# A change to a kernel

A Trainium2 kernel in Tile for eight cores. Each change is traced through the code before it is run; then its result is given, and at the end why.

## The inputs

From the reference program:

~~~python
kernel_name = 'mk_conv_attn_hybrid_d2_conv_nchw128_340f67'
~~~

The reference program's inputs, by name, type and shape, before any split over the cores:

~~~text
x: bfloat16 [8, 128, 64, 64]
L0_conv_W_in: bfloat16 [128, 512]
L0_conv_conv_w: bfloat16 [256, 2]
L0_conv_conv_b: bfloat16 [256]
L0_conv_W_x: bfloat16 [256, 40]
L0_conv_W_dt: bfloat16 [8, 256]
L0_conv_b_dt: bfloat16 [256]
L0_conv_A_log: bfloat16 [256, 16]
L0_conv_D: bfloat16 [256]
L0_conv_W_out: bfloat16 [256, 128]
L0_conv_gn_gamma: bfloat16 [128]
L0_conv_gn_beta: bfloat16 [128]
L1_attn_W1: bfloat16 [256, 16]
L1_attn_b1: bfloat16 [16]
L1_attn_w2: bfloat16 [16, 1]
L1_attn_b2: bfloat16 [1]
L1_ffn_gate_w: bfloat16 [64, 128]
L1_ffn_gate_b: bfloat16 [64]
L1_ffn_weight1: bfloat16 [64, 129, 512]
L1_ffn_weight2: bfloat16 [64, 513, 128]
~~~

## The kernel

This version passes the check below. Parts that the changes do not touch are left out, as marked.

~~~python
import numpy as np
import concourse.bass as bass
import concourse.tile as tile
from concourse import mybir
from concourse.kernels.custom_comms.mesh import (
    tile_mesh_allgather_device,
    tile_mesh_alltoall_device,
)
BF = mybir.dt.bfloat16
F32 = mybir.dt.float32
ALU = mybir.AluOpType
AF = mybir.ActivationFunctionType
GROUPS8 = [list(range(8))]
L = 4096
LN2_50 = 34.657359027997264
# ... lines 16 to 22 left out
def _tables():
    ident = np.eye(128, dtype=np.float32)
    upper = np.triu(np.ones((128, 128), np.float32), 1)
    grp = np.kron(np.eye(4), np.ones((32, 32))).astype(np.float32) / (32.0 * L)
# ... lines 27 to 31 left out
    return ident, upper, grp, signs
class _Act:
# ... lines 34 to 38 left out
    def _after(self, ins, first):
        info = mybir.DependencyInfo(mybir.DependencyClass.NoSync, mybir.DependencyReason.DATA)
        self.tc.add_manual_dep(ins.ins, first.ins.name, info, reason="act table order")
    def activation(self, *args, **kw):
        i = self.sc.activation(*args, **kw)
        if self.load is not None:
            self._after(i, self.load)
        self.since.append(i)
        return i
    def table(self, name):
        load = self.sc.preload_act_table_set(name)
        for i in self.since:
            self._after(load, i)
        if self.load is not None and not self.since:
            self._after(load, self.load)
        self.load, self.since = load, []
def kernel(tc: tile.TileContext, ins: dict, outs: list) -> None:
    nc = tc.nc
    V, G, T = nc.vector, nc.gpsimd, nc.tensor
    S = _Act(tc)
    out = outs[0]
    ident_np, upper_np, grp_np, signs_np = _tables()
    ident_d = nc.inline_tensor(ident_np, name="ident_tab")
    upper_d = nc.inline_tensor(upper_np, name="upper_tab")
    grp_d = nc.inline_tensor(grp_np, name="grp_tab")
    signs_d = nc.inline_tensor(signs_np, name="signs_tab")
    bc_dram = nc.dram_tensor("bc_scratch", [32, 2, 2048], BF)
    with tc.tile_pool(name="outer", bufs=1) as op:
        xt = op.tile([128, L + 2], BF, name="xt")
        o_sb = op.tile([128, L], F32, name="o_sb")
        ident = op.tile([128, 128], F32, name="ident")
        identb = op.tile([128, 128], BF, name="identb")
        upper = op.tile([128, 128], BF, name="upper")
        grp = op.tile([128, 128], F32, name="grp")
# ... lines 73 to 78 stand in the diff
            nc.sync.dma_start(out=xt[:, 2 + 1024 * i : 2 + 1024 * (i + 1)], in_=xin[:, 1024 * i : 1024 * (i + 1)])
        S.dma_start(out=ident[:], in_=ident_d[:, :])
        S.dma_start(out=grp[:], in_=grp_d[:, :])
        G.dma_start(out=identb[:], in_=ident_d[:, :])
        G.dma_start(out=upper[:], in_=upper_d[:, :])
        V.memset(ones16[:], 1.0)
        def col(ap):
            return ap.rearrange("(p o) -> p o", o=1)
        with (
            tc.tile_pool(name="mam", bufs=1) as mp,
            tc.tile_pool(name="mw", bufs=2) as mw,
            tc.tile_pool(name="mw3", bufs=3) as mw3,
            tc.tile_pool(name="bcp", bufs=5) as bcp,
            tc.tile_pool(name="tmpp", bufs=1) as tmpp,
        ):
# ... lines 94 to 109 left out
            S.dma_start(out=win[:], in_=ins["L0_conv_W_in"][:, :])
            S.dma_start(out=cw[:], in_=ins["L0_conv_conv_w"].rearrange("d k -> (d k)").rearrange("(o f) -> o f", o=1).partition_broadcast(128))
            S.dma_start(out=wx[:], in_=ins["L0_conv_W_x"].rearrange("(h p) n -> p h n", p=128))
            S.dma_start(out=wdt[:], in_=ins["L0_conv_W_dt"][:, :])
            S.dma_start(out=wout[:], in_=ins["L0_conv_W_out"].rearrange("(h p) n -> p h n", p=128))
            S.dma_start(out=alogb[:], in_=ins["L0_conv_A_log"].rearrange("(h p) n -> p h n", p=128))
            for i, k in enumerate(("L0_conv_conv_b", "L0_conv_b_dt", "L0_conv_D")):
                for h in range(2):
                    G.dma_start(out=smallb[:, 2 * i + h : 2 * i + h + 1], in_=col(ins[k][128 * h : 128 * (h + 1)]))
            G.dma_start(out=smallb[:, 6:7], in_=col(ins["L0_conv_gn_gamma"][:]))
            G.dma_start(out=smallb[:, 7:8], in_=col(ins["L0_conv_gn_beta"][:]))
            V.tensor_copy(small[:], smallb[:])
            V.tensor_copy(gam[:], small[:, 6:8])
            bdt30 = mp.tile([128, 2], F32, name="bdt30")
            c30 = mp.tile([128, 1], F32, name="c30")
            V.tensor_scalar(bdt30[:], small[:, 2:4], -1.0, 30.0, op0=ALU.mult, op1=ALU.add)
            V.memset(c30[:], 30.0)
            cwv = cw[:].rearrange("p (d k) -> p d k", k=2)
            V.tensor_tensor(w0[:], win[:, 0:256], cwv[:, :, 0], op=ALU.mult)
            V.tensor_tensor(w1[:], win[:, 0:256], cwv[:, :, 1], op=ALU.mult)
            for h in range(2):
# ... lines 131 to 136 stand in the diff
                    for p in range(2):
                        for h in range(2):
                            ps = pps.tile([128, 1024], F32, name="pj")
                            for q in range(2):
                                ks = slice(1024 * half + 512 * q, 1024 * half + 512 * (q + 1))
                                pv = prv[:, ks, 1] if p == 0 else cur[:, ks, 0]
                                T.matmul(ps[:, 512 * q : 512 * q + 512], w1[:, 128 * h : 128 * h + 128], cur[:, ks, p], start=True, stop=False)
                                T.matmul(ps[:, 512 * q : 512 * q + 512], w0[:, 128 * h : 128 * h + 128], pv, start=False, stop=True)
                            S.activation(xh[:, h, p, 1024 * half : 1024 * half + 1024], ps[:], AF.Silu, bias=small[:, h : h + 1])
                    for p in range(2):
                        ps = pps.tile([128, 1024], F32, name="pj")
                        for q in range(2):
                            ks = slice(1024 * half + 512 * q, 1024 * half + 512 * (q + 1))
                            for h in range(2):
                                T.matmul(ps[0:40, 512 * q : 512 * q + 512], wx[:, h, :], xh[:, h, p, ks], start=(h == 0), stop=(h == 1))
                        V.tensor_copy(xd[:, p, 1024 * half : 1024 * half + 1024], ps[0:40, :])
                    hs = slice(1024 * half, 1024 * half + 1024)
                    nc.sync.dma_start(out=bc_dram[:, :, hs], in_=xd[8:40, :, hs])
                for p in range(2):
                    for h in range(2):
                        for half in range(2):
                            ps = pps.tile([128, 1024], F32, name="pj")
                            for q in range(2):
# ... lines 160 to 165 stand in the diff
            with (
                tc.tile_pool(name="psq", bufs=4, space=bass.MemoryType.PSUM) as psq,
                tc.tile_pool(name="psy", bufs=1, space=bass.MemoryType.PSUM) as psy,
            ):
                ch = {}
                it = {}
                def bcast(ap):
                    return ap.unsqueeze(1).to_broadcast([128, 2, 512])
                def prep_mm(c, h, p):
                    d = ch.setdefault(c, {})
                    ks = slice(512 * c, 512 * c + 512)
# ... lines 177 to 184 left out
                    T.matmul(ps[:], wdt[:, 128 * h : 128 * h + 128], xd[0:8, p, ks], start=True, stop=True)
                    S.activation(d["dt"][:, h, p, :], ps[:], AF.Identity, bias=small[:, 2 + h : 3 + h])
                    S.activation(tmp[:, p, :], ps[:], AF.Relu, scale=-1.0, bias=bdt30[:, h : h + 1])
                def prep_act(c, h):
                    tmp = ch[c]["tmp"]
                    S.activation(tmp[:], tmp[:], AF.Exp, scale=-1.0, bias=c30[:])
                    S.activation(tmp[:], tmp[:], AF.Ln, bias=1.0)
                def prep_dt(c, h):
                    d = ch[c]
                    ks = slice(512 * c, 512 * c + 512)
                    V.tensor_tensor(d["dt"][:, h, :, :], d["dt"][:, h, :, :], d["tmp"][:], op=ALU.max)
                    G.tensor_tensor(d["u"][:, h, :, :], d["dt"][:, h, :, :], xh[:, h, :, ks], op=ALU.mult)
                    G.tensor_tensor(d["dts"][:, h, :], d["dt"][:, h, 0, :], d["dt"][:, h, 1, :], op=ALU.add)
                def prep_cb1(c):
                    d = ch[c]
                    ks = slice(512 * c, 512 * c + 512)
# ... lines 201 to 204 left out
                    G.tensor_tensor(cbp[:], bc16[:, 0, :], bc16[:, 1, :], op=ALU.mult)
                def prep_cb2(c):
                    d = ch[c]
                    ps = psq.tile([128, 512], F32, name="q")
                    T.matmul(ps[:], ones16[:], d["cbp"][:], start=True, stop=True)
                    d["wcb"] = wcb = mw.tile([128, 2, 512], BF, name="wcb")
                    for h in range(2):
                        V.tensor_tensor(wcb[:, h, :], ps[:], d["u"][:, h, 0, :], op=ALU.mult)
# ... lines 213 to 225 left out
                def load(i):
                    c, n = divmod(i, 16)
                    ks = slice(512 * c, 512 * c + 512)
                    d = it[i] = {}
                    d["bc"] = bc = bcp.tile([128, 2, 2, 512], BF, name="bc")
                    for z in range(2):
                        nc.sync.dma_start(out=bc[:, z, :, :], in_=bc_dram[16 * z + n : 16 * z + n + 1, :, ks].partition_broadcast(128))
                def exps(i):
# ... lines 234 to 237 left out
                    for h in range(2):
                        S.activation(d["a"][:, h, :, :], k["dt"][:, h, :, :], AF.Exp, scale=aneg[:, h, n : n + 1])
                        S.activation(d["P"][:, h, :], k["dts"][:, h, :], AF.Exp, scale=aneg[:, h, n : n + 1])
                def b_even(i):
                    d, k = it[i], ch[i // 16]
                    d["be"] = mw3.tile([128, 2, 512], BF, name="be")
                    V.tensor_tensor(d["be"][:], k["u"][:, :, 0, :], bcast(d["bc"][:, 0, 0, :]), op=ALU.mult)
                def b_odd(i):
                    d, k = it[i], ch[i // 16]
                    d["bo"] = mw3.tile([128, 2, 512], BF, name="bo")
                    G.tensor_tensor(d["bo"][:], k["u"][:, :, 1, :], bcast(d["bc"][:, 0, 1, :]), op=ALU.mult)
# ... lines 249 to 279 left out
                def ge_op(i):
                    d = it[i]
                    d["ge"] = mw.tile([128, 2, 512], BF, name="ge")
                    V.tensor_tensor(d["ge"][:], d["ca"][:], d["H"][:, :, 0:512], op=ALU.mult)
                def go_op(i):
                    d = it[i]
                    d["go"] = mw.tile([128, 2, 512], BF, name="go")
                    G.tensor_tensor(d["go"][:], d["H"][:, :, 1:513], bcast(d["bc"][:, 1, 1, :]), op=ALU.mult)
                def y_mm(i):
                    c, n = divmod(i, 16)
                    ks = slice(512 * c, 512 * c + 512)
                    d, k = it[i], ch[c]
                    if n == 0:
                        k["ye"] = psy.tile([128, 2, 512], F32, name="ye")
                        k["yo"] = psy.tile([128, 2, 512], F32, name="yo")
                        for h in range(2):
                            T.matmul(k["ye"][:, h, :], diagd[:, h, :], xh[:, h, 0, ks], start=True, stop=False)
                            T.matmul(k["ye"][:, h, :], identb[:], k["wcb"][:, h, :], start=False, stop=False)
                            T.matmul(k["yo"][:, h, :], diagd[:, h, :], xh[:, h, 1, ks], start=True, stop=False)
                    for h in range(2):
                        T.matmul(k["ye"][:, h, :], identb[:], d["ge"][:, h, :], start=False, stop=(n == 15))
                    for h in range(2):
                        T.matmul(k["yo"][:, h, :], identb[:], d["go"][:, h, :], start=False, stop=(n == 15))
                    del it[i]
                def gate(c):
                    k = ch[c]
                    ks = slice(512 * c, 512 * c + 512)
                    k["yg"] = mw.tile([128, 2, 2, 512], BF, name="yg")
                    V.tensor_tensor(k["yg"][:, :, 0, :], k["ye"][:], sz[:, :, 0, ks], op=ALU.mult)
                    V.tensor_tensor(k["yg"][:, :, 1, :], k["yo"][:], sz[:, :, 1, ks], op=ALU.mult)
                def proj(c, p):
                    k = ch[c]
                    ps = psq.tile([128, 512], F32, name="q")
                    for h in range(2):
                        T.matmul(ps[:], wout[:, h, :], k["yg"][:, h, p, :], start=(h == 0), stop=(h == 1))
                    ov = o_sb[:, 1024 * c : 1024 * c + 1024].rearrange("c (k p) -> c p k", p=2)
                    j = 2 * c + p
                    S.activation(ov[:, p, :], ps[:], AF.Identity, accum_out=gstat[:, 0, j : j + 1])
                    sq = mw.tile([128, 512], BF, name="sq")
                    S.activation(sq[:], ps[:], AF.Square, accum_out=gstat[:, 1, j : j + 1])
# ... lines 320 to 323 left out
                E = mybir.EngineType
                with tc.manual_schedule(engines={E.PE, E.DVE, E.Pool, E.Activation}):
# ... lines 326 to 334 left out
                    for i in range(64):
# ... lines 336 to 356 left out
                        if i + 2 < 64:
                            b_even(i + 2)
                        if i > 0:
                            y_mm(i - 1)
                        if n == 2 and c > 0:
                            proj(c - 1, 0)
                        if n == 3 and c > 0:
                            proj(c - 1, 1)
                        if 4 <= n <= 13 and pieces:
                            pieces.pop(0)()
                    y_mm(63)
# ... lines 368 to 387 stand in the diff
                tc.tile_pool(name="aps1", bufs=1, space=bass.MemoryType.PSUM) as nps,
# ... lines 389 to 456 stand in the diff
                        V.bn_aggr(mv[:, k, 0:2], st6[:, k, :])
                    V.tensor_scalar(mv[:, :, 2], mv[:, :, 1], 1e-5, None, op0=ALU.add)
                def rstd(mv):
# ... lines 460 to 467 stand in the diff
                    V.tensor_copy(ttok[:, 4 * c : 4 * c + 4, :], ps[:])
                def f_stat(c):
                    d = fe[c]
                    d["mv"] = aw.tile([128, 4, 4], F32, name="mv")
                    stats(ttok[:, 4 * c : 4 * c + 4, :], d["mv"])
                def f_rstd(c):
                    rstd(fe[c]["mv"])
                def f_xln(c):
                    mv = fe[c]["mv"]
# ... lines 477 to 676 stand in the diff
                first = True
                for e in range(8):
                    for hc in range(4):
                        hs = slice(128 * hc, 128 * hc + 128)
                        T.matmul(ph[:, e, hc, :], fw1[:, e, hs], pool_r[:, :, e], start=first, stop=False, skip_group_check=True)
# ... lines 682 to 688 stand in the diff
                for e in range(8):
                    for hc in range(4):
                        T.matmul(po[:, :, e], fw2[:, e, hc, :], hT[:, e, hc, :], start=first, stop=False, skip_group_check=True)
                        first = False
                    T.matmul(po[:, :, e], fw2b[:, e, :], ones[:], start=False, stop=True, skip_group_check=True)
                o_s = fp.tile([128, 8, 8], BF, name="o_s")
                o_r = fp.tile([128, 8, 8], BF, name="o_r")
                V.tensor_copy(o_s[:], po[:])
                tile_mesh_alltoall_device(tc, o_r[:], o_s[:], replica_groups=GROUPS8)
                psb = fps.tile([64, 128], BF, name="pt")
                T.transpose(psb[:], o_r[:].rearrange("p a b -> p (a b)"), identb[:])
                oe = fp.tile([64, 128], BF, name="oe")
                V.tensor_copy(oe[:], psb[:])
                fin = fp.tile([128, L], BF, name="fin")
                every = fp.tile([128, 8, L], BF, name="every")
                for c in range(8):
                    cs = slice(512 * c, 512 * c + 512)
                    ps = fps.tile([128, 512], F32, name="pf")
                    T.matmul(ps[:], oe[:], psel[:, cs], start=True, stop=True)
                    V.tensor_tensor(fin[:, cs], ps[:], o_sb[:, cs], op=ALU.add)
                tile_mesh_allgather_device(tc, every[:], fin[:], "R p f -> S p R f", replica_groups=GROUPS8)
# ... lines 710 to 712 left out
~~~

## The check

Each version is built for the chip and then run in the instruction-level simulator with its race detector on. The run must end, and the outputs must be finite and agree with the reference within bounds. A version can fail by a data race, a semaphore race, a deadlock, NaN or inf, wrong values, a read of memory that it has not written, or a refusal by the build. The simulator fills memory that was never written with NaN and refuses most reads of bytes that still belong to an earlier tile. Tile gives a tile its slot at its first write; tiles of one tag take their slots in the order in which the code first writes them, while other ready work may be reordered; a deadlock over slots is found when the kernel is built.

## Change 1, to the kernel above

~~~diff
--- before.py
+++ after.py
@@ -73,6 +73,18 @@
         ones16 = op.tile([16, 128], BF, name="ones16")
         gam = op.tile([128, 2], F32, name="gam")
         gstat = op.tile([128, 2, 8], F32, name="gstat")
+        w1t = op.tile([128, 2, 16], BF, name="w1t")
+        w2b = op.tile([16, 1], BF, name="w2b")
+        b1b = op.tile([16, 1], BF, name="b1b")
+        b1f = op.tile([16, 1], F32, name="b1f")
+        b2b = op.tile([128, 1], BF, name="b2b")
+        b2f = op.tile([128, 1], F32, name="b2f")
+        gbb = op.tile([64, 1], BF, name="gbb")
+        gb = op.tile([64, 1], F32, name="gb")
+        gwb = op.tile([64, 128], BF, name="gwb")
+        gwt = op.tile([128, 64], BF, name="gwt")
+        sgn = op.tile([16, 512], BF, name="sgn")
+        coef = op.tile([128, 4], F32, name="coef")
         xin = ins["x"].rearrange("b c h w -> (b c) (h w)")
         V.memset(xt[:, 0:2], 0.0)
         for i in range(4):
@@ -131,6 +143,13 @@
                 V.tensor_scalar(diagd[:, h, :], identb[:], small[:, 4 + h : 5 + h], None, op0=ALU.mult)
             cur = xt[:, 2 : 2 + L].rearrange("c (k p) -> c k p", p=2)
             prv = xt[:, 0:L].rearrange("c (k p) -> c k p", p=2)
+            G.dma_start(out=sgn[:], in_=signs_d[:, :])
+            nc.sync.dma_start(out=w1t[:], in_=ins["L1_attn_W1"].rearrange("(z p) a -> p z a", p=128))
+            nc.sync.dma_start(out=w2b[:], in_=ins["L1_attn_w2"][:, :])
+            nc.sync.dma_start(out=b1b[:], in_=col(ins["L1_attn_b1"][:]))
+            nc.sync.dma_start(out=b2b[:], in_=col(ins["L1_attn_b2"][:]).partition_broadcast(128))
+            nc.sync.dma_start(out=gwb[:], in_=ins["L1_ffn_gate_w"][:, :])
+            nc.sync.dma_start(out=gbb[:], in_=col(ins["L1_ffn_gate_b"][:]))
             S.table("silu_and_others")
             with tc.tile_pool(name="pps", bufs=4, space=bass.MemoryType.PSUM) as pps:
                 for half in range(2):
@@ -160,6 +179,16 @@
                                 ks = slice(1024 * half + 512 * q, 1024 * half + 512 * (q + 1))
                                 T.matmul(ps[:, 512 * q : 512 * q + 512], win[:, 256 + 128 * h : 384 + 128 * h], cur[:, ks, p], start=True, stop=True)
                             S.activation(sz[:, h, p, 1024 * half : 1024 * half + 1024], ps[:], AF.Silu)
+                V.tensor_copy(b1f[:], b1b[:])
+                V.tensor_copy(b2f[:], b2b[:])
+                V.tensor_copy(gb[:], gbb[:])
+                ps = pps.tile([128, 1024], F32, name="pj")
+                for i in range(4):
+                    T.matmul(ps[:, i : i + 1], sgn[:, 128 * i : 128 * i + 128], w2b[:], start=(i == 0), stop=(i == 3), skip_group_check=True)
+                V.tensor_copy(coef[:], ps[:, 0:4])
+                psb = pps.tile([128, 2048], BF, name="pj")
+                T.transpose(psb[:, 0:64], gwb[:], identb[0:64, 0:64])
+                V.tensor_copy(gwt[:], psb[:, 0:64])
             S.table("natural_log_exp_and_others")
             S.activation(aneg[:], alogb[:], AF.Exp)
             V.tensor_scalar(aneg[:], aneg[:], -1.0, None, op0=ALU.mult)
@@ -368,20 +397,19 @@
                     gate(3)
                     proj(3, 0)
                     proj(3, 1)
-        with (
-            tc.tile_pool(name="att", bufs=1) as ap,
-            tc.tile_pool(name="tailp", bufs=1) as tp,
-        ):
+        with tc.tile_pool(name="tailp", bufs=1) as tp:
             lg = tp.tile([64, L], F32, name="lg")
+            cand = tp.tile([64, 64], F32, name="cand")
+            ncm = tp.tile([64, 8], F32, name="ncm")
+            csum = tp.tile([64, 8], F32, name="csum")
             xln2 = tp.tile([128, 32, 128], BF, name="xln2")
-            gwt = tp.tile([128, 64], F32, name="gwt")
-            gb = tp.tile([64, 1], F32, name="gb")
             fw1 = tp.tile([128, 8, 512], BF, name="fw1")
             fw1b = tp.tile([1, 8, 512], BF, name="fw1b")
             fw2 = tp.tile([128, 8, 4, 128], BF, name="fw2")
             fw2b = tp.tile([1, 8, 128], BF, name="fw2b")
             with (
                 tc.tile_pool(name="attb", bufs=1) as bp,
+                tc.tile_pool(name="aw1", bufs=1) as aw1,
                 tc.tile_pool(name="aw", bufs=2) as aw,
                 tc.tile_pool(name="aw3", bufs=3) as aw3,
                 tc.tile_pool(name="aps", bufs=3, space=bass.MemoryType.PSUM) as dps,
@@ -389,68 +417,43 @@
             ):
                 gs = bp.tile([128, 2], F32, name="gs")
                 gsc = bp.tile([128, 8], F32, name="gsc")
-                w1t = bp.tile([128, 2, 16], BF, name="w1t")
-                w2b = bp.tile([16, 1], BF, name="w2b")
-                b1b = bp.tile([16, 1], BF, name="b1b")
-                b1f = bp.tile([16, 1], F32, name="b1f")
-                b2b = bp.tile([128, 1], BF, name="b2b")
-                b2f = bp.tile([128, 1], F32, name="b2f")
-                gbb = bp.tile([64, 1], BF, name="gbb")
-                gwb = bp.tile([64, 128], BF, name="gwb")
-                sgn = bp.tile([16, 512], BF, name="sgn")
-                coef = bp.tile([128, 4], F32, name="coef")
                 Vt = bp.tile([128, 4, L], BF, name="Vt")
                 xln = bp.tile([128, 32, 130], BF, name="xln")
                 ttok = bp.tile([128, 32, 128], F32, name="ttok")
-                G.dma_start(out=sgn[:], in_=signs_d[:, :])
-                nc.sync.dma_start(out=w1t[:], in_=ins["L1_attn_W1"].rearrange("(z p) a -> p z a", p=128))
-                nc.sync.dma_start(out=w2b[:], in_=ins["L1_attn_w2"][:, :])
-                nc.sync.dma_start(out=b1b[:], in_=col(ins["L1_attn_b1"][:]))
-                nc.sync.dma_start(out=b2b[:], in_=col(ins["L1_attn_b2"][:]).partition_broadcast(128))
-                nc.sync.dma_start(out=gwb[:], in_=ins["L1_ffn_gate_w"][:, :])
-                nc.sync.dma_start(out=gbb[:], in_=col(ins["L1_ffn_gate_b"][:]))
                 nc.sync.dma_start(out=fw1[:], in_=ins["L1_ffn_weight1"][:, 0:128, :].rearrange("e d h -> d e h"))
                 nc.sync.dma_start(out=fw1b[:], in_=ins["L1_ffn_weight1"][:, 128:129, :].rearrange("e o h -> o e h"))
                 for e in range(8):
                     nc.sync.dma_start(out=fw2[:, e, :, :], in_=ins["L1_ffn_weight2"][e, 0:512, :].rearrange("(c p) o -> p c o", p=128))
                 nc.sync.dma_start(out=fw2b[:], in_=ins["L1_ffn_weight2"][:, 512:513, :].rearrange("e z o -> z e o"))
-                V.tensor_copy(b1f[:], b1b[:])
-                V.tensor_copy(b2f[:], b2b[:])
-                V.tensor_copy(gb[:], gbb[:])
                 G.memset(xln[:, :, 128:129], 1.0)
-                ps = nps.tile([128, 2, 512], F32, name="av")
-                for i in range(4):
-                    T.matmul(ps[:, 0, i : i + 1], sgn[:, 128 * i : 128 * i + 128], w2b[:], start=(i == 0), stop=(i == 3), skip_group_check=True)
-                V.tensor_copy(coef[:], ps[:, 0, 0:4])
-                psb = nps.tile([128, 512], BF, name="x")
-                T.transpose(psb[:, 0:64], gwb[:], identb[0:64, 0:64])
-                V.tensor_copy(gwt[:], psb[:, 0:64])
-                S.table("natural_log_exp_and_others")
                 V.tensor_reduce(gs[:], gstat[:, :, 0:8], axis=mybir.AxisListType.X, op=ALU.add)
-                ps = nps.tile([128, 2, 512], F32, name="av")
-                T.matmul(ps[:, 0, 0:2], grp[:], gs[:], start=True, stop=True)
-                V.tensor_copy(gsc[:, 0:2], ps[:, 0, 0:2])
+                ps = nps.tile([128, 512], F32, name="x")
+                T.matmul(ps[:, 0:2], grp[:], gs[:], start=True, stop=True)
+                V.tensor_copy(gsc[:, 0:2], ps[:, 0:2])
                 V.tensor_tensor(gsc[:, 2:3], gsc[:, 0:1], gsc[:, 0:1], op=ALU.mult)
                 V.tensor_tensor(gsc[:, 3:4], gsc[:, 1:2], gsc[:, 2:3], op=ALU.subtract)
                 V.tensor_scalar(gsc[:, 3:4], gsc[:, 3:4], 1e-5, None, op0=ALU.add)
                 S.activation(gsc[:, 4:5], gsc[:, 3:4], AF.Ln)
                 S.activation(gsc[:, 4:5], gsc[:, 4:5], AF.Exp, scale=-0.5)
+                S.table("silu_and_others")
                 V.tensor_tensor(gsc[:, 5:6], gsc[:, 4:5], gam[:, 0:1], op=ALU.mult)
                 V.tensor_tensor(gsc[:, 6:7], gsc[:, 0:1], gsc[:, 5:6], op=ALU.mult)
                 V.tensor_tensor(gsc[:, 7:8], gam[:, 1:2], gsc[:, 6:7], op=ALU.subtract)
-                S.table("silu_and_others")
-                for i in range(4):
-                    cs = slice(1024 * i, 1024 * i + 1024)
+                for i in range(8):
+                    cs = slice(512 * i, 512 * i + 512)
                     S.activation(o_sb[:, cs], o_sb[:, cs], AF.Silu, scale=gsc[:, 5:6], bias=gsc[:, 7:8])
                 for i in range(8):
                     cs = slice(512 * i, 512 * i + 512)
-                    (G if i % 2 else V).tensor_tensor(o_sb[:, cs], o_sb[:, cs], xt[:, 2 + 512 * i : 514 + 512 * i], op=ALU.add)
+                    (V if i < 2 else G).tensor_tensor(o_sb[:, cs], o_sb[:, cs], xt[:, 2 + 512 * i : 514 + 512 * i], op=ALU.add)
                 S.table("natural_log_exp_and_others")
-                lnb = bp.tile([128, 1], F32, name="lnb")
-                V.memset(lnb[:], -LN2_50)
                 fe, tl, un = {}, {}, {}
+                early = [True]
+                def scratch(shape, dt):
+                    if early[0]:
+                        return dps.tile(shape, dt, name="d")
+                    return nps.tile(shape, dt, name="x")
                 def stats(src, mv):
-                    st6 = aw.tile([128, 4, 6], F32, name="st6")
+                    st6 = aw1.tile([128, 4, 6], F32, name="st6")
                     for k in range(4):
                         V.bn_stats(st6[:, k, :], src[:, k, :])
                     for k in range(4):
@@ -460,8 +463,8 @@
                     S.activation(mv[:, :, 2], mv[:, :, 2], AF.Ln)
                     S.activation(mv[:, :, 2], mv[:, :, 2], AF.Exp, scale=-0.5)
                 def f_tok(c):
-                    d = fe[c] = {}
-                    ps = nps.tile([128, 4, 128], F32, name="x")
+                    fe[c] = {}
+                    ps = scratch([128, 4, 128], F32)
                     for k in range(4):
                         t0 = 512 * c + 128 * k
                         T.transpose(ps[:, k, :], o_sb[:, t0 : t0 + 128], ident[:])
@@ -477,200 +480,257 @@
                     for k in range(4):
                         V.tensor_scalar(xln[:, 4 * c + k, 0:128], ttok[:, 4 * c + k, :], mv[:, k, 0:1], mv[:, k, 2:3], op0=ALU.subtract, op1=ALU.mult)
                 def f_tr(c):
-                    psb = nps.tile([128, 512], BF, name="x")
+                    psb = scratch([128, 512], BF)
                     for k in range(4):
                         T.transpose(psb[:, 128 * k : 128 * k + 128], xln[:, 4 * c + k, 0:128], identb[:])
                     fe[c]["xlt"] = aw.tile([128, 512], BF, name="xlt")
                     V.tensor_copy(fe[c]["xlt"][:], psb[:])
                 def f_fg(c, z):
                     d = fe[c]
-                    ps = nps.tile([128, 512], F32, name="x")
+                    ps = scratch([128, 512], F32)
                     T.matmul(ps[0:16, :], w1t[:, z, :], d["xlt"][:], start=True, stop=True)
                     if z == 0:
-                        d["fg"] = aw.tile([16, 2, 512], BF, name="fg")
-                        V.tensor_scalar(d["fg"][:, 0, :], ps[0:16, :], b1f[:], None, op0=ALU.add)
-                        d["U"] = aw.tile([128, 4, 512], BF, name="U")
-                        d["UN"] = aw.tile([128, 4, 512], BF, name="UN")
+                        d["f"] = aw.tile([16, 512], BF, name="f")
+                        V.tensor_scalar(d["f"][:], ps[0:16, :], b1f[:], None, op0=ALU.add)
+                        d["U"] = aw3.tile([128, 4, 512], BF, name="U")
+                        d["UN"] = aw3.tile([128, 4, 512], BF, name="UN")
                     else:
-                        V.tensor_copy(d["fg"][:, 1, :], ps[0:16, :])
+                        d["g"] = aw.tile([16, 512], BF, name="g")
+                        V.tensor_copy(d["g"][:], ps[0:16, :])
                 def f_uv(c, z, i):
                     d = fe[c]
-                    ps = nps.tile([128, 512], F32, name="x")
-                    T.matmul(ps[:], sgn[:, 128 * i : 128 * i + 128], d["fg"][:, z, :], start=True, stop=True)
+                    ps = scratch([128, 512], F32)
+                    T.matmul(ps[:], sgn[:, 128 * i : 128 * i + 128], (d["g"] if z else d["f"])[:], start=True, stop=True)
                     if z == 0:
                         S.activation(d["U"][:, i, :], ps[:], AF.Exp)
                         V.tensor_scalar(d["UN"][:, i, :], d["U"][:, i, :], coef[:, i : i + 1], None, op0=ALU.mult)
                     else:
                         S.activation(Vt[:, i, 512 * c : 512 * c + 512], ps[:], AF.Exp)
                 def feat_pieces(c):
-                    fs = [lambda: f_tok(c), lambda: f_stat(c), lambda: f_rstd(c), lambda: f_xln(c), lambda: f_tr(c), lambda: f_fg(c, 0), lambda: f_fg(c, 1)]
-                    for z in range(2):
+                    fs = [lambda: f_tok(c), lambda: f_stat(c), lambda: f_rstd(c), lambda: f_xln(c), lambda: f_tr(c)]
+                    for z in (1, 0):
+                        fs.append(lambda z=z: f_fg(c, z))
                         for i in range(4):
                             fs.append(lambda z=z, i=i: f_uv(c, z, i))
                     return fs
                 def t_t2(c):
                     d = tl[c] = {}
                     av = un[c]["av"]
-                    rec = aw.tile([128, 4], F32, name="rec")
+                    rec = aw1.tile([128, 4], F32, name="rec")
                     V.tensor_scalar(rec[:], av[:, :, 128], 1e-10, None, op0=ALU.add)
                     V.reciprocal(rec[:], rec[:])
-                    d["t2"] = t2 = aw.tile([128, 4, 128], F32, name="t2")
+                    d["t2"] = t2 = aw1.tile([128, 4, 128], F32, name="t2")
                     for k in range(4):
                         V.scalar_tensor_tensor(t2[:, k, :], av[:, k, 0:128], rec[:, k : k + 1], ttok[:, 4 * c + k, :], op0=ALU.mult, op1=ALU.add)
                 def t_stat(c):
                     d = tl[c]
-                    d["mv"] = aw.tile([128, 4, 4], F32, name="mv2")
+                    d["mv"] = aw1.tile([128, 4, 4], F32, name="mv2")
                     stats(d["t2"][:], d["mv"])
                 def t_rstd(c):
                     rstd(tl[c]["mv"])
                 def t_xf(c):
                     d = tl[c]
                     mv = d["mv"]
-                    d["xf"] = xf = aw.tile([128, 4, 128], F32, name="xf")
+                    xf = aw1.tile([128, 4, 128], F32, name="xf")
                     for k in range(4):
                         V.tensor_scalar(xf[:, k, :], d["t2"][:, k, :], mv[:, k, 0:1], mv[:, k, 2:3], op0=ALU.subtract, op1=ALU.mult)
-                    G.tensor_copy(xln2[:, 4 * c : 4 * c + 4, :], xf[:])
+                    hi = xln2[:, 4 * c : 4 * c + 4, :]
+                    d["lo"] = lo_ = aw1.tile([128, 4, 128], BF, name="lo")
+                    G.tensor_copy(hi, xf[:])
+                    G.tensor_tensor(lo_[:], xf[:], hi, op=ALU.subtract)
                 def t_tr(c):
                     d = tl[c]
-                    ps = nps.tile([128, 4, 128], F32, name="x")
-                    for k in range(4):
-                        T.transpose(ps[:, k, :], d["xf"][:, k, :], ident[:])
-                    d["xft"] = aw.tile([128, 512], F32, name="xft")
-                    V.tensor_copy(d["xft"][:], ps[:].rearrange("p a b -> p (a b)"))
+                    ps = scratch([128, 2, 4, 128], BF)
+                    for k in range(4):
+                        T.transpose(ps[:, 0, k, :], xln2[:, 4 * c + k, :], identb[:])
+                    for k in range(4):
+                        T.transpose(ps[:, 1, k, :], d["lo"][:, k, :], identb[:])
+                    d["xt"] = aw1.tile([128, 2, 512], BF, name="xt2")
+                    V.tensor_copy(d["xt"][:], ps[:].rearrange("p z a b -> p z (a b)"))
                 def t_lg(c):
-                    ps = nps.tile([128, 512], F32, name="x")
-                    T.matmul(ps[0:64, :], gwt[:], tl[c]["xft"][:], start=True, stop=True)
-                    V.tensor_scalar(lg[:, 512 * c : 512 * c + 512], ps[0:64, :], gb[:], None, op0=ALU.add)
+                    d = tl[c]
+                    cs = slice(512 * c, 512 * c + 512)
+                    ps = scratch([128, 512], F32)
+                    for z in range(2):
+                        T.matmul(ps[0:64, :], gwt[:], d["xt"][:, z, :], start=(z == 0), stop=(z == 1))
+                    V.tensor_scalar(lg[:, cs], ps[0:64, :], gb[:], None, op0=ALU.add)
+                    V.max(cand[:, 8 * c : 8 * c + 8], lg[:, cs])
+                    V.tensor_scalar(ncm[:, c : c + 1], cand[:, 8 * c : 8 * c + 1], -1.0, None, op0=ALU.mult)
+                def t_ex(c):
+                    cs = slice(512 * c, 512 * c + 512)
+                    junk = aw1.tile([64, 512], BF, name="junk")
+                    S.activation(junk[:], lg[:, cs], AF.Exp, bias=ncm[:, c : c + 1], accum_out=csum[:, c : c + 1])
                 def t_t2t(c):
                     d = tl[c]
-                    ps = nps.tile([128, 4, 128], F32, name="x")
+                    ps = scratch([128, 4, 128], F32)
                     for k in range(4):
                         T.transpose(ps[:, k, :], d["t2"][:, k, :], ident[:])
                     V.tensor_copy(o_sb[:, 512 * c : 512 * c + 512], ps[:].rearrange("p a b -> p (a b)"))
                 def tail_pieces(c):
-                    return [lambda f=f: f(c) for f in (t_stat, t_rstd, t_xf, t_tr, t_lg, t_t2t)]
-                units = [(c, jb) for c in range(8) for jb in range(4 * c + 4)]
-                def lo(u):
-                    c, jb = units[u]
-                    return 128 * max(0, jb - 4 * c)
-                def sc_d(u):
-                    c, jb = units[u]
-                    i0, js, U = lo(u), slice(128 * jb, 128 * jb + 128), fe[c]["U"]
-                    w = un[u, 0] = {}
-                    w["d"] = []
-                    for g in range(2):
-                        d = dps.tile([128, 512], F32, name="d")
-                        w["d"].append(d)
-                        for hf in range(2):
-                            i = 2 * g + hf
-                            T.matmul(d[:, i0:512], Vt[:, i, js], U[:, i, i0:512], start=(hf == 0), stop=(hf == 1))
-                def sc_n(u):
-                    c, jb = units[u]
-                    i0, js, UN = lo(u), slice(128 * jb, 128 * jb + 128), fe[c]["UN"]
-                    w = un[u, 0]
-                    w["n"] = []
+                    return [lambda f=f: f(c) for f in (t_stat, t_rstd, t_xf, t_t2t, t_tr, t_lg, t_ex)]
+                pairs = [(c, j) for c in range(8) for j in range(2 * c + 2)]
+                npair = len(pairs)
+                def lo(k):
+                    c, j = pairs[k]
+                    return 128 * max(0, 2 * j - 4 * c)
+                def prod(dst, k, y, g, key):
+                    c, j = pairs[k]
+                    i0, jb, U = lo(k), 2 * j + y, fe[c][key]
+                    for hf in range(2):
+                        i = 2 * g + hf
+                        T.matmul(dst[:, i0:512], Vt[:, i, 128 * jb : 128 * jb + 128], U[:, i, i0:512], start=(hf == 0), stop=(hf == 1))
+                def sc_d(k, yg):
+                    w = un.setdefault((k, 0), {"d": [], "n": []})
+                    d = dps.tile([128, 512], F32, name="d")
+                    w["d"].append(d)
+                    prod(d, k, yg // 2, yg % 2, "U")
+                def sc_n(k, y):
+                    w = un[k, 0]
                     for g in range(2):
                         d = nps.tile([128, 512], F32, name=f"n{g}")
                         w["n"].append(d)
-                        for hf in range(2):
-                            i = 2 * g + hf
-                            T.matmul(d[:, i0:512], Vt[:, i, js], UN[:, i, i0:512], start=(hf == 0), stop=(hf == 1))
-                def act_r(u):
-                    w, i0 = un[u, 0], lo(u)
-                    lnd = aw.tile([128, 2, 512], F32, name="lnd")
+                        prod(d, k, y, g, "UN")
+                def act_r(k):
+                    w, i0 = un[k, 0], lo(k)
+                    lnd = aw1.tile([128, 4, 512], F32, name="lnd")
+                    for yg in range(4):
+                        S.activation(lnd[:, yg, i0:512], w["d"][yg][:, i0:512], AF.Ln, scale=float(2.0**-50))
+                    w["R"] = aw.tile([128, 4, 512], BF, name="R")
+                    S.activation(w["R"][:, :, i0:512], lnd[:, :, i0:512], AF.Exp, scale=-1.0)
+                    w["T"] = aw.tile([128, 4, 512], BF, name="Tt")
+                def dve_t(k, y):
+                    w, i0 = un[k, 0], lo(k)
                     for g in range(2):
-                        S.activation(lnd[:, g, i0:512], w["d"][g][:, i0:512], AF.Ln, scale=float(2.0**-50))
-                    w["R"] = aw3.tile([128, 2, 512], BF, name="R")
-                    S.activation(w["R"][:, :, i0:512], lnd[:, :, i0:512], AF.Exp, scale=-1.0, bias=lnb[:, 0:1])
-                def dve_t(u):
-                    w, i0 = un[u, 0], lo(u)
-                    Tt = aw3.tile([128, 2, 512], BF, name="Tt")
-                    for g in range(2):
-                        V.tensor_tensor(Tt[:, g, i0:512], w["n"][g][:, i0:512], w["R"][:, g, i0:512], op=ALU.mult)
-                    w["s"] = aw3.tile([128, 512], BF, name="s")
-                    G.tensor_tensor(w["s"][:, i0:512], Tt[:, 0, i0:512], Tt[:, 1, i0:512], op=ALU.add)
-                def act_e(u):
-                    c, jb = units[u]
-                    w, i0 = un[u, 0], lo(u)
-                    w["e"] = e = aw3.tile([128, 512], BF, name="e")
-                    S.activation(e[:, i0:512], w["s"][:, i0:512], AF.Exp, bias=b2f[:])
-                    if jb >= 4 * c:
-                        G.tensor_tensor(e[:, i0 : i0 + 128], e[:, i0 : i0 + 128], upper[:], op=ALU.mult)
-                def av_mm(u):
-                    c, jb = units[u]
-                    if jb == 0:
+                        yg = 2 * y + g
+                        V.tensor_tensor(w["T"][:, yg, i0:512], w["n"][yg][:, i0:512], w["R"][:, yg, i0:512], op=ALU.mult)
+                def pool_s(k):
+                    w, i0 = un[k, 0], lo(k)
+                    w["s"] = aw.tile([128, 2, 512], BF, name="s")
+                    tv = w["T"][:].rearrange("p (y g) n -> p y g n", g=2)
+                    G.tensor_tensor(w["s"][:, :, i0:512], tv[:, :, 0, i0:512], tv[:, :, 1, i0:512], op=ALU.add)
+                def act_e(k):
+                    c, j = pairs[k]
+                    w, i0 = un[k, 0], lo(k)
+                    w["e"] = e = aw3.tile([128, 2, 512], BF, name="e")
+                    S.activation(e[:, :, i0:512], w["s"][:, :, i0:512], AF.Exp, scale=float(2.0**-50), bias=b2f[:])
+                    for y in range(2):
+                        m0 = 128 * (2 * j + y - 4 * c)
+                        if m0 >= 0:
+                            G.tensor_tensor(e[:, y, m0 : m0 + 128], e[:, y, m0 : m0 + 128], upper[:], op=ALU.mult)
+                def av_mm(k):
+                    c, j = pairs[k]
+                    if j == 0:
                         un[c] = {"av": nps.tile([128, 4, 256], F32, name="av")}
-                    av, e = un[c]["av"], un[u, 0]["e"]
-                    for sb in range(max(0, jb - 4 * c), 4):
-                        T.matmul(av[:, sb, 0:129], e[:, 128 * sb : 128 * sb + 128], xln[:, jb, 0:129], start=(jb == 0 and sb % 2 == 0), stop=(jb == 4 * c + sb), skip_group_check=True)
-                    if jb == 4 * c + 3:
+                    av, e = un[c]["av"], un[k, 0]["e"]
+                    for y in range(2):
+                        jb = 2 * j + y
+                        for sb in range(max(0, jb - 4 * c), 4):
+                            T.matmul(av[:, sb, 0:129], e[:, y, 128 * sb : 128 * sb + 128], xln[:, jb, 0:129], start=(jb == 0 and sb % 2 == 0), stop=(jb == 4 * c + sb), skip_group_check=True)
+                    del un[k, 0]
+                    if j == 2 * c + 1:
                         t_t2(c)
-                        todo.extend(tail_pieces(c))
-                todo = []
-                for f in feat_pieces(0):
-                    f()
+                        tails.extend(tail_pieces(c))
+                tails = []
+                feats = {c: feat_pieces(c) for c in range(8)}
                 E = mybir.EngineType
                 with tc.manual_schedule(engines={E.PE, E.DVE, E.Pool, E.Activation}):
-                    nu = len(units)
-                    sc_d(0)
-                    for u in range(nu + 3):
-                        if u < nu:
-                            c, jb = units[u]
-                            if jb == 0 and c < 7:
-                                fts = feat_pieces(c + 1)
-                                left = 4 * c + 3
-                            need = u + 1 < nu and units[u + 1][1] == 0
-                            k = len(fts) if left <= 1 else -(-len(fts) // left)
-                            for _ in range(k):
-                                fts.pop(0)()
-                            left -= 1
-                            if todo:
-                                todo.pop(0)()
-                            if u + 1 < nu:
-                                sc_d(u + 1)
-                            sc_n(u)
-                            act_r(u)
-                            dve_t(u)
-                        elif todo:
-                            todo.pop(0)()
-                        if 0 <= u - 2 < nu:
-                            act_e(u - 2)
-                        if 0 <= u - 3 < nu:
-                            av_mm(u - 3)
-                    while todo:
-                        todo.pop(0)()
+                    f0, f1 = feats.pop(0), feats.pop(1)
+                    for i in range(len(f0) + 3):
+                        if i < len(f0):
+                            f0[i]()
+                        if i >= 3:
+                            f1[i - 3]()
+                    for yg in range(3):
+                        sc_d(0, yg)
+                    sc_d(0, 3)
+                    early[0] = False
+                    for k in range(npair + 2):
+                        live = k < npair
+                        take = []
+                        if live:
+                            c, j = pairs[k]
+                            nf = feats.get(c + 1, [])
+                            steps = 2 * c + 2 - j - 1
+                            need = len(nf) if steps <= 0 else -(-len(nf) // steps)
+                            for _ in range(need):
+                                take.append(nf.pop(0))
+                            while len(take) < 2 and tails:
+                                take.append(tails.pop(0))
+                            nf2 = feats.get(c + 2, []) if j >= 3 else []
+                            while len(take) < 2 and nf:
+                                take.append(nf.pop(0))
+                            while len(take) < 2 and nf2:
+                                take.append(nf2.pop(0))
+                        else:
+                            take, tails[:] = tails[:], []
+                        half = len(take) // 2 if len(take) > 2 else 1
+                        if live:
+                            act_r(k)
+                            sc_n(k, 0)
+                            if k + 1 < npair and pairs[k + 1][1] != 0:
+                                sc_d(k + 1, 0)
+                                sc_d(k + 1, 1)
+                            dve_t(k, 0)
+                        for f in take[:half]:
+                            f()
+                        if live and k + 1 < npair:
+                            if pairs[k + 1][1] == 0:
+                                for f in take[half:]:
+                                    f()
+                                take = []
+                                sc_d(k + 1, 0)
+                                sc_d(k + 1, 1)
+                            sc_d(k + 1, 2)
+                        if 0 <= k - 1 < npair:
+                            act_e(k - 1)
+                        for f in take[half:]:
+                            f()
+                        if k >= 2:
+                            av_mm(k - 2)
+                        if live:
+                            sc_n(k, 1)
+                            if k + 1 < npair:
+                                sc_d(k + 1, 3)
+                            dve_t(k, 1)
+                            pool_s(k)
+                    early[0] = True
+                    while tails:
+                        tails.pop(0)()
             with (
                 tc.tile_pool(name="ffn", bufs=1) as fp,
+                tc.tile_pool(name="ffw", bufs=2) as fw,
                 tc.tile_pool(name="fps", bufs=2, space=bass.MemoryType.PSUM) as fps,
             ):
                 top = fp.tile([64, 8], F32, name="top")
-                nmax = fp.tile([64, 1], F32, name="nmax")
-                ssum = fp.tile([64, 1], F32, name="ssum")
-                E = fp.tile([64, L], F32, name="E")
-                E2 = fp.tile([64, L], F32, name="E2")
+                gm = fp.tile([64, 4], F32, name="gm")
+                sc8 = fp.tile([64, 8], F32, name="sc8")
                 psel = fp.tile([64, L], BF, name="psel")
                 pselT = fp.tile([128, 32, 64], BF, name="pselT")
-                V.max(top[:], lg[:])
-                V.tensor_scalar(nmax[:], top[:, 0:1], -1.0, None, op0=ALU.mult)
-                S.activation(E[:], lg[:], AF.Exp, bias=nmax[:], accum_out=ssum[:])
-                S.activation(top[:], top[:], AF.Exp, bias=nmax[:])
-                V.match_replace(E2[:], top[:], E[:], 0.0)
-                V.tensor_tensor(E[:], E[:], E2[:], op=ALU.subtract)
-                V.reciprocal(ssum[:], ssum[:])
-                V.tensor_scalar(psel[:], E[:], ssum[:], None, op0=ALU.mult)
-                for g in range(4):
-                    psb = fps.tile([128, 8, 64], BF, name="pt")
-                    for k in range(8):
-                        b = 8 * g + k
+                V.max(top[:], cand[:])
+                V.tensor_scalar(gm[:, 0:1], top[:, 0:1], -1.0, None, op0=ALU.mult)
+                S.activation(sc8[:], ncm[:], AF.Exp, scale=-1.0, bias=gm[:, 0:1])
+                V.tensor_tensor(sc8[:], sc8[:], csum[:], op=ALU.mult)
+                V.tensor_reduce(gm[:, 1:2], sc8[:], axis=mybir.AxisListType.X, op=ALU.add)
+                S.activation(gm[:, 2:3], gm[:, 1:2], AF.Ln)
+                V.tensor_tensor(gm[:, 3:4], gm[:, 0:1], gm[:, 2:3], op=ALU.subtract)
+                pp = fps.tile([128, 64], F32, name="pp")
+                for c in range(8):
+                    cs = slice(512 * c, 512 * c + 512)
+                    pc = fw.tile([64, 512], BF, name="pc")
+                    S.activation(pc[:], lg[:, cs], AF.Exp, bias=gm[:, 3:4])
+                    V.scalar_tensor_tensor(psel[:, cs], lg[:, cs], top[:, 7:8], pc[:], op0=ALU.is_ge, op1=ALU.mult)
+                    psb = fps.tile([128, 4, 64], BF, name="pt")
+                    for k in range(4):
+                        b = 4 * c + k
                         T.transpose(psb[:, k, :], psel[:, 128 * b : 128 * b + 128], identb[0:64, 0:64])
-                    V.tensor_copy(pselT[:, 8 * g : 8 * g + 8, :], psb[:])
-                pp = fps.tile([128, 64], F32, name="pp")
-                for b in range(32):
-                    T.matmul(pp[:], xln2[:, b, :], pselT[:, b, :], start=(b == 0), stop=(b == 31))
-                pool_s = fp.tile([128, 8, 8], BF, name="pool_s")
+                    V.tensor_copy(pselT[:, 4 * c : 4 * c + 4, :], psb[:])
+                    for b in range(4 * c, 4 * c + 4):
+                        T.matmul(pp[:], xln2[:, b, :], pselT[:, b, :], start=(b == 0), stop=(b == 31))
+                S.table("gelu_and_others")
+                pool_s_ = fp.tile([128, 8, 8], BF, name="pool_s")
                 pool_r = fp.tile([128, 8, 8], BF, name="pool_r")
-                V.tensor_copy(pool_s[:].rearrange("p a b -> p (a b)"), pp[:])
-                tile_mesh_alltoall_device(tc, pool_r[:], pool_s[:], replica_groups=GROUPS8)
+                V.tensor_copy(pool_s_[:].rearrange("p a b -> p (a b)"), pp[:])
+                tile_mesh_alltoall_device(tc, pool_r[:], pool_s_[:], replica_groups=GROUPS8)
                 ones = fp.tile([1, 8], BF, name="ones")
                 V.memset(ones[:], 1.0)
                 ph = fps.tile([128, 8, 4, 8], F32, name="pp")
@@ -682,7 +742,6 @@
                         first = False
                         T.matmul(ph[:, e, hc, :], fw1b[:, e, hs], ones[:], start=False, stop=True, skip_group_check=True)
                 hT = fp.tile([128, 8, 4, 8], BF, name="hT")
-                S.table("gelu_and_others")
                 S.activation(hT[:], ph[:], AF.Gelu)
                 po = fps.tile([128, 8, 8], F32, name="pp")
                 first = True
~~~

### Trace

1. Hunks in order.
   - Outer pool: adds twelve small tiles (`w1t` to `coef`).
   - Before the projection: seven DMAs fill some of them.
   - End of `pps`: two `pj` tiles give `coef` and `gwt`; `gwt` becomes BF.
   - Tail pools: `cand`, `ncm` and `csum` are added, and a one-buffer pool `aw1` takes `st6`, `rec`, `t2`, `mv2`, `xf`, `lo`, `xt2`, `junk`, `lnd`.
   - Group norm: scratch moves to tag `x`, one table load goes, and the adds are shared differently.
   - Features: `scratch` picks tag `d` or `x`; `g` is made before `f`; `U` and `UN` get three buffers.
   - Tail: hi/lo split, per-chunk top 8 and sums.
   - Score loop: pairs of key blocks, a new schedule of `feats` and `tails`.
   - FFN: a threshold replaces `match_replace`; the gelu table load moves.

2. Early tiles. `ps = pps.tile([128, 1024], F32, name="pj")` is 4 KiB, and `[128, 2048]` BF is also 4 KiB, so the tag's size is unchanged. The four one-column products have `start=(i == 0)`, so later columns find clear bits and overwrite, as the Trainium skill's PSUM page states. `sgn`, `w2b` and `gwb` are written by the new DMAs before these reads. `sgn` casts through the GpSimd queue, which the DMA page allows. Closed.

3. SBUF in the attention phase, per partition with 32-byte padding.
   - Outer pool: 8224 + 16384 + 512 + 256 + 256 + 512 + 256 + 32 + 64, then 64 + 224 + 256 + 128 + 1024 + 32, gives 28224.
   - `tailp`: 16384 + 256 + 32 + 32 + 4·8192 + 2048 = 51520.
   - `attb`: 64 + 32768 + 8320 + 16384 = 57536.
   - `aw1`: 96 + 32 + 2048 + 64 + 2048 + 1024 + 2048 + 1024 + 8192 = 16576.
   - `aw`: 2·(64 + 3·1024 + 2·4096 + 2048) = 26752.
   - `aw3`: 3·(4096 + 4096 + 2048) = 30720.
   - The total is 211328, against about 208 KiB. It fits with about 1500 bytes left.

4. PSUM: `d` takes 3 banks, `x`, `n0` and `n1` one each, and `av` (4 KiB) two. That is 8 of 8. The BF scratch `[128, 2, 4, 128]` is 2048 bytes, one bank.

5. Does the fourth `d` tile hang? `sc_d(0, 3)` needs the slot of `d[0]`. Its reader is the first `Ln` of `act_r(0)`, on ScalarE, which needs only `sc_d(0, 0)` and nothing behind `sc_d(0, 3)`. Later, `sc_d(k + 1, 3)` waits for the first `Ln` of `act_r(k + 1)`; ScalarE work ahead of it, such as `act_e(k - 1)`, depends on `pool_s(k - 1)`, already traced. `n0` and `n1` for `y=1` wait for `dve_t(k, 0)`, earlier on VectorE. No cycle here.

6. `U` with three buffers: chunk c+2 can start only at `j >= 3` of chunk c, when chunk c-1 has had its last `prod`. This closes.

7. One-buffer tail tiles. `t_t2(c)` creates `t2`, and `t_stat`, `t_xf` and `t_t2t` read it from `tails`. Question: are all readers of `t2` for chunk c traced before `t_t2(c + 1)` writes? The pairs are k=0,1 for c=0, k=2..5 for c=1 and k=6..11 for c=2. `feat_pieces` has 5 + 2·5 = 15 entries. `feats` 0 and 1 are consumed before the loop.

8. The loop by hand.
   - k=0, 1: `feats.get(1, [])` is empty, `j < 3`, and nothing is taken.
   - k=2 (c=1, j=0): steps = 3, need = 5 of `feats[2]`.
   - k=3 (j=1): steps = 2, need = ceil(10/2) = 5. At its end `av_mm(1)` meets `j == 2 * c + 1` for c=0: `t_t2(0)` runs and seven tail pieces are appended.
   - k=4 (j=2): steps = 1, need = 5. The list already has five, so `while len(take) < 2 and tails` takes none.
   - k=5 (j=3): `nf` is empty, so two tail pieces go, `t_stat(0)` and `t_rstd(0)`.
   - k=6 (c=2, j=0): `nf` is `feats[3]`, 15 long, steps = 5, need = 3. No tail piece is taken.
   - k=7 (j=1): 12 left, steps = 4, need = 3. Again none. Then `av_mm(5)` runs; pair 5 is (1, 3) and 3 == 2·1 + 1, so `t_t2(1)` is called.

9. At that point `tails` still holds `t_xf(0)`, `t_t2t(0)`, `t_tr(0)`, `t_lg(0)` and `t_ex(0)`. `t_t2(1)` issues `V.scalar_tensor_tensor(t2[:, k, :], ...)` into `t2 = aw1.tile([128, 4, 128], F32, name="t2")`. The tag has one slot, held by chunk 0's `t2`. That slot is released only after all its accessors, among them the `V.tensor_scalar(xf[:, k, :], d["t2"][:, k, :], ...)` of `t_xf(0)`, traced later.

10. Could VectorE run `t_xf(0)` first? Both are VectorE instructions inside `tc.manual_schedule(engines={E.PE, E.DVE, E.Pool, E.Activation})`, which names VectorE among the engines whose order is fixed by hand. The write stands in front of `t_xf(0)` on that engine and waits for a release that `t_xf(0)` must give. The Trainium skill's PSUM page also gives VectorE's queue as strict FIFO, so the chip could not pass it either. The previous version's two `t2` buffers gave room that one buffer removes. The cycle is closed.

11. Could the popping differ? `need` is at least 3 at both k=6 and k=7, and the tail loop is guarded by `len(take) < 2`, so five readers remain whatever the timing.

12. Remaining places.
   - `R = 2^50/d` is undone by the `2.0**-50` scale in `act_e`.
   - The masks at `m0` cover each diagonal block, and `av_mm` reads only columns at or above `i0`.
   - The top 8 of eight chunk top-8 lists is the global top 8, and `gm[:, 3:4]` is minus the maximum minus the log of the sum.
   - FFN PSUM has three tags with two buffers, six banks.
   - The removed natural-log load follows an earlier load of the same set; lines between are left out.

13. The space fits narrowly, so the first certain fault is the slot cycle on `t2` between chunks 0 and 1, independent of timing. The forecast is a deadlock found when the kernel is built.

Verdict before the run: it deadlocks (chance of passing: 6 in 100).

### Result

The version deadlocked.

~~~text
concourse.bass_interp.DeadlockException: Deadlock detected!
Tile t2_3580 (needed by I-3581, InstTensorScalarPtr from kernel.py::524) is waiting for a slot of tag 't2' (without tag= or offset=, a tile's tag is its name) of pool 'aw1' (bufs=1); all of that tag's slots are held by t2_3312.
Tile n0_3606 (needed by I-3607, InstMatmult from kernel.py::581) is waiting for a slot of tag 'n0' (without tag= or offset=, a tile's tag is its name) of pool 'aps1' (bufs=1); all of that tag's slots are held by n0_3585.
If the tiles on a line above must be live at the same time, raise bufs= for their tag or give some of them another tag.
Core 0, ins I-3582, InstTensorScalarPtr from kernel.py::524 deadlocked waiting for instruction I-3581, InstTensorScalarPtr from kernel.py::524 to start in instruction I-3582
Core 0, ins I-3583, InstTensorScalarPtr from kernel.py::524 deadlocked waiting for instruction I-3582, InstTensorScalarPtr from kernel.py::524 to start in instruction I-3583
Core 0, ins I-3594, InstTensorTensor from kernel.py::605 deadlocked waiting for instruction I-3584, InstTensorScalarPtr from kernel.py::524 to start in instruction I-3594
Core 0, ins I-3595, InstTensorTensor from kernel.py::605 deadlocked waiting for instruction I-3594, InstTensorTensor from kernel.py::605 to start in instruction I-3595
Core 0, ins I-3597, InstTensorTensor from kernel.py::610 deadlocked waiting for instruction I-3595, InstTensorTensor from kernel.py::605 to complete in instruction I-3597
Core 0, ins I-3597, InstTensorTensor from /opt
~~~

## Trying a fix

Steps 8 to 10 found this. t2_3580 is the tile of `t_t2(1)`, I-3581 its first write, and t2_3312 chunk 0's tile. The n0_3606 line follows: VectorE stands behind I-3581. A second buffer needs 2048 bytes against about 1500 left, so `tails` must empty before `t_t2(c)`.

~~~diff
--- before.py
+++ after.py
@@ -629,4 +629,6 @@
                     del un[k, 0]
                     if j == 2 * c + 1:
+                        while tails:
+                            tails.pop(0)()
                         t_t2(c)
                         tails.extend(tail_pieces(c))
~~~

The drain puts every reader of the previous chunk's `t2` before the next write, at all eight chunk ends. The pieces keep their order, so `mv2`, `lo` and `xt2` stay safe with one buffer, and each `x` scratch is written and read inside one piece. No space is added. The remaining risk is a fault that the deadlock hid: wrong values from the new logits and threshold, a race, or a left-out line. Chance of passing: 80 in 100.

The patched version passed the check.

The run confirms that draining cures the slot cycle for the check; the patched version was not run on a chip. The drain orders more than `t2` needs. "`tails` must empty" is too strong: only `t_xf` and `t_t2t` had to be issued, not `t_tr`, `t_lg` and `t_ex`. Of "all eight chunk ends", only four find work, by count of the patched loop: five pieces before `t_t2(1)`, `t_t2(2)` and `t_t2(3)`, and two (`t_lg(3)` and `t_ex(3)`) before `t_t2(4)`. Before `t_t2(0)` and before `t_t2(5)` to `t_t2(7)`, `tails` is already empty. Given up is part of the spread of tail work.

## Why change 1 failed

The rule comes from the check's text and the message: a tile takes its slot at its first write, and a tag whose slots are all held makes that write wait. Where the engine order is fixed by hand, the release must therefore not stand behind the write.

Before the change the loop itself protected `t2`. It ran `if todo: todo.pop(0)()` once per unit, beside the features and not after them. A chunk left six pieces, and the next had at least eight units, so all readers were issued in time; by count, even one slot would have held. The new `while len(take) < 2 and tails` serves the queue only in steps that the features leave free.

Two slots under the failing version's loop would not be enough either. By count (not run), it would stop again at k=21, where `t_t2(3)` needs chunk 1's slot while that chunk's readers still wait. The drain does not depend on that count: it empties the queue before each new `t2`.

On a chip. The build stops while the instructions are being ordered, so no program exists and nothing reaches a chip.

The trace in hindsight. The forecast was right. Steps 7 to 10 decided it: one `t2` slot, the loop counted to k=7, and the fixed VectorE order. Step 10's remark on the two earlier buffers tells only half: the new way of serving `tails` is as much the fault as the lost buffer.

Step 11 is false at "five readers remain". Five pieces remain, but only `t_xf(0)` and `t_t2t(0)` read `t2`; `t_tr` reads `xln2` and `lo`, `t_lg` reads `xt`, and `t_ex` reads `lg`. The cycle stands with two.

The sums of step 3 recount to 211328 and about 1500. The patched version adds no tile and passed, so the space doubt is settled. Step 12's remark on the removed table load rests on left-out lines, as it said itself. The trace named no second fault.

To carry over. When a change cuts a tag's buffers, or changes how the work queue that holds its readers is served, under a hand-fixed engine order, count step by step. No reader of the tile whose slot is to be reused may stand behind the first write that needs the slot on the same engine, or depend on work behind that write; with N slots released in turn that is the tile N before. A queue that is served only after other work has filled the step may not advance at all.
